# A change to a kernel

A Trainium2 kernel in Tile for eight cores. Each change is traced through the code before it is run; then its result is given, and at the end why.

## The inputs

The reference program's inputs, by name, type and shape, before any split over the cores:

~~~text
x: bfloat16 [32, 512, 512]
adj: bfloat16 [32, 512, 512]
L0_gnn_Wq: bfloat16 [512, 512]
L0_gnn_bq: bfloat16 [512]
L0_gnn_Wk: bfloat16 [512, 512]
L0_gnn_bk: bfloat16 [512]
L0_gnn_Wv: bfloat16 [512, 512]
L0_gnn_bv: bfloat16 [512]
L0_gnn_Wo: bfloat16 [512, 512]
L0_gnn_bo: bfloat16 [512]
L0_gnn_gamma: bfloat16 [512]
L0_gnn_beta: bfloat16 [512]
L1_gnn_fc_w: bfloat16 [512, 512]
L1_gnn_fc_b: bfloat16 [512]
L1_gnn_q_w: bfloat16 [1, 512]
L1_gnn_q_b: bfloat16 [1]
L1_gnn_k_w: bfloat16 [1, 512]
L1_gnn_k_b: bfloat16 [1]
~~~

## The kernel

This version passes the check below.

~~~python
import itertools
import concourse.bass as bass
import concourse.tile as tile
from concourse import mybir
from concourse.libnrt import PhysicalAddress, get_dma_mask_from_physical
from concourse.masks import make_identity
from concourse.replica_groups import logical_to_physical_core_id
F32 = mybir.dt.float32
BF = mybir.dt.bfloat16
AF = mybir.ActivationFunctionType
ALU = mybir.AluOpType
PSUM = bass.MemoryType.PSUM
NB, N, D, H, DK = 4, 512, 512, 8, 64
LN_EPS, ADJ_MIN, NEG, SLOPE = 1e-5, 1e-8, 1e9, 0.01
CORE = ("core_a", "core_b", "hbm")
def input_shard_spec():
    return {"x": (CORE, None, None), "adj": (CORE, None, None)}
def kernel(tc, ins, outs):
    nc = tc.nc
    out = outs[0]
    recv = [nc.dram_tensor(f"recv{i}", [8, 128, D], BF) for i in range(4 * NB)]
    with (
        tc.sbuf_pool(name="const", bufs=1) as cp,
        tc.sbuf_pool(name="io", bufs=3) as iop,
        tc.sbuf_pool(name="l0", bufs=2) as l0,
        tc.sbuf_pool(name="obp", bufs=6) as obp,
        tc.sbuf_pool(name="l1", bufs=2) as l1,
        tc.sbuf_pool(name="hp", bufs=1) as hpool,
        tc.sbuf_pool(name="ep", bufs=2) as ep,
        tc.sbuf_pool(name="mm", bufs=2) as mmp,
        tc.sbuf_pool(name="small", bufs=2) as sp,
        tc.tile_pool(name="psqk", bufs=2, space=PSUM) as psqk,
        tc.tile_pool(name="pspv", bufs=1, space=PSUM) as pspv,
        tc.tile_pool(name="psm", bufs=3, space=PSUM) as psm,
        tc.collective(replica_groups=[list(range(8))], shared_outs=[r[:, :, :] for r in recv], sems=4 * NB) as cc,
    ):
        nc.scalar.preload_act_table_set("natural_log_exp_and_others")
        pid = nc.sync.partition_id()
        warm = cp.tile([128, 512], BF, name="warm")
        nc.vector.memset(warm[:], 0.0)
        wps = psqk.tile([128, 2, 512], F32, name="qk")
        for _ in range(12):
            nc.tensor.matmul(wps[:, 0, :], warm[:, 0:128], warm[:], start=True, stop=True)
        ident = cp.tile([128, 128], BF, name="ident")
        make_identity(nc, ident[:])
        def load_x(b):
            xs = iop.tile([128, 4, D], BF, name="xs")
            nc.sync.dma_start(out=xs[:], in_=ins["x"][b].rearrange("(t p) d -> p t d", p=128))
            return xs
        def load_a(b):
            aj = iop.tile([128, 4, N], BF, name="aj")
            nc.sync.dma_start(out=aj[:], in_=ins["adj"][b].rearrange("(t p) d -> p t d", p=128))
            return aj
        def load_w(name, tag):
            w = l1.tile([128, 4, D], BF, name=tag)
            nc.sync.dma_start(out=w[:], in_=ins[name][:, :].rearrange("(t p) d -> p t d", p=128))
            return w
        def col_bias(src, name):
            t = cp.tile([128, 4], BF, name="cb_" + name)
            nc.sync.dma_start(out=t[:], in_=src.rearrange("(t p) -> p t", p=128))
            return t
        def row_bc(src, name):
            t = cp.tile([128, src.shape[0]], BF, name="rb_" + name)
            nc.sync.dma_start(out=t[:], in_=src.unsqueeze(0).broadcast_to([128, src.shape[0]]))
            return t
        def tr_chunk(pool, src, dst, j2, post=None):
            ps = pool.tile([128, 2, 512], BF, name="ps")
            for jj in range(2):
                for i in range(4):
                    j = 2 * j2 + jj
                    nc.tensor.transpose(ps[:, jj, i * 128:(i + 1) * 128], src[:, i, j * 128:(j + 1) * 128], ident[:])
            o = dst[:, 2 * j2:2 * j2 + 2, :]
            if post is None:
                nc.vector.tensor_copy(o, ps[:])
            else:
                post(o, ps[:], 2 * j2)
        def mm4(ps, lhs, rhs):
            for c in range(4):
                nc.tensor.matmul(ps, lhs(c), rhs(c), start=c == 0, stop=c == 3)
        wT = {}
        C = {}
        B = [dict() for _ in range(NB)]
        def prep_w(pool, key, w, post=None):
            t = cp.tile([128, 4, D], BF, name="T_" + key)
            wT[key] = t
            for j2 in range(2):
                tr_chunk(pool, w, t, j2, post)
                yield
        def proj(b, pool):
            s = B[b]
            s["xT"] = l0.tile([128, 4, N], BF, name="xT")
            for j2 in range(2):
                tr_chunk(pool, s["xs"], s["xT"], j2)
                yield
            s["qT"] = l0.tile([128, 4, N], BF, name="qT")
            s["kT"] = l0.tile([128, 4, N], BF, name="kT")
            s["V"] = V = l0.tile([128, 4, H, DK + 1], BF, name="V")
            nc.gpsimd.memset(V[:, :, :, DK:DK + 1], 1.0)
            s["ajT"] = l0.tile([128, 4, N], BF, name="ajT")
            def qk(o):
                for (w, dst, bias) in (("q", s["qT"], C["bq8"]), ("k", s["kT"], C["bkf"])):
                    ps = pool.tile([128, 512], F32, name="ps")
                    mm4(ps[:], lambda c: wT[w][:, c, o * 128:(o + 1) * 128], lambda c: s["xT"][:, c, :])
                    nc.scalar.activation(dst[:, o, :], ps[:], AF.Identity, bias=bias[:, o:o + 1])
                    yield
            yield from qk(0)
            for j2 in range(2):
                tr_chunk(pool, s["aj"], s["ajT"], j2, post=lambda o, i, j: nc.vector.tensor_scalar_max(o, i, ADJ_MIN))
                yield
            for t in range(4):
                ps = pool.tile([128, 512], F32, name="ps")
                mm4(ps[:], lambda c: s["xT"][:, c, t * 128:(t + 1) * 128], lambda c: wT["v"][:, c, :])
                nc.scalar.copy(V[:, t, :, 0:DK], ps[:].rearrange("p (h d) -> p h d", h=H))
                yield
            for o in range(1, 4):
                yield from qk(o)
        def attention(b):
            s = B[b]
            s["OT"] = OT = l0.tile([128, 4, N], BF, name="OT")
            s["r"] = rall = sp.tile([128, H, 4], F32, name="rall")
            def pvs(hp, E):
                O = l0.tile([128, 4, 128], BF, name="O")
                for e in range(2):
                    h = 2 * hp + e
                    pv = pspv.tile([128, 4, DK + 1], F32, name="pv")
                    for qt in range(4):
                        for kt in range(4):
                            nc.tensor.matmul(pv[:, qt, :], E[:, kt, e, qt * 128:(qt + 1) * 128], s["V"][:, kt, h, :], start=kt == 0, stop=kt == 3)
                        if qt == 1:
                            yield
                    nc.vector.reciprocal(rall[:, h, :], pv[:, :, DK])
                    nc.vector.tensor_tensor(O[:, :, e * DK:(e + 1) * DK], pv[:, :, 0:DK],
                                            rall[:, h, :].unsqueeze(2).broadcast_to([128, 4, DK]), ALU.mult)
                    yield
                ps = psm.tile([128, 512], BF, name="ps")
                for t in range(4):
                    nc.tensor.transpose(ps[:, t * 128:(t + 1) * 128], O[:, t, :], ident[:])
                nc.vector.tensor_copy(OT[:, hp, :], ps[:])
                yield
            prev = iter(())
            for hp in range(4):
                E = ep.tile([128, 4, 2, N], BF, name="E")
                for kt in range(4):
                    ps = psqk.tile([128, 2, 512], F32, name="qk")
                    for e in range(2):
                        r = slice(64 * e, 64 * e + 64)
                        nc.tensor.matmul(ps[:, e, :], s["kT"][r, hp, kt * 128:(kt + 1) * 128], s["qT"][r, hp, :], start=True, stop=True)
                    nc.scalar.activation(E[:, kt], ps[:], AF.Exp)
                    nc.vector.tensor_tensor(E[:, kt], E[:, kt], s["ajT"][:, kt, :].unsqueeze(1).broadcast_to([128, 2, N]), ALU.mult)
                    next(prev, None)
                    yield
                old, prev = prev, pvs(hp, E)
                for _ in old:
                    pass
            for _ in prev:
                yield
        def route(src, dst):
            a, d = logical_to_physical_core_id(src), logical_to_physical_core_id(dst)
            return get_dma_mask_from_physical(a, d), d
        def send(dst, src, sem):
            for arm in tc.SwitchCoreId([mybir.EngineType.Pool], n=128):
                rank, base = arm.logical % 8, arm.logical - arm.logical % 8
                mask, d = route(arm.logical, base)
                pa = PhysicalAddress.from_phys(d, node_id=arm.node_id_4)
                cc.remote_dma(dst[rank, :, :], src, remote_sem=sem, pid=pa.pnc, routing_id=pa.rid, dma_engine_mask=mask)
                if rank == 0:
                    inc = sum(bin(route(base + r, base)[0]).count("1") for r in range(8))
                    cc.wait_inc(sem, inc, acquire=[dst[:, :, :]])
        def post_a(b, pool):
            s = B[b]
            OT = s["OT"]
            pl = pool.tile([128, 4, 4], F32, name="ps")
            for t in range(4):
                for c in range(8):
                    src = OT if c < 4 else s["xT"]
                    nc.tensor.matmul(pl[:, t, :], src[:, c % 4, t * 128:(t + 1) * 128], C["wv"][:, c, :], start=c == 0, stop=c == 7)
            qk1 = sp.tile([128, 4, 2], F32, name="qk1")
            nc.vector.tensor_tensor(qk1[:], pl[:, :, 0:2], C["hc"][:].unsqueeze(1).broadcast_to([128, 4, 2]), ALU.add)
            nc.vector.tensor_tensor(qk1[:], pl[:, :, 2:4], qk1[:], ALU.add)
            yield
            hh = hpool.tile([128, 4, D], F32, name="hh")
            st = sp.tile([128, 4, 6], F32, name="st")
            mv = sp.tile([128, 4, 2], F32, name="mv")
            for t in range(4):
                xe = mmp.tile([128, D], F32, name="xe")
                nc.gpsimd.tensor_tensor(xe[:], s["xs"][:, t, :], C["boe"][:], ALU.add)
                ps = pool.tile([128, 512], F32, name="ps")
                mm4(ps[:], lambda c: OT[:, c, t * 128:(t + 1) * 128], lambda c: wT["o"][:, c, :])
                nc.vector.tensor_tensor(hh[:, t, :], ps[:], xe[:], ALU.add)
                nc.vector.bn_stats(st[:, t, :], hh[:, t, :])
                nc.vector.bn_aggr(mv[:, t, :], st[:, t, :])
                yield
            rstd = sp.tile([128, 4], F32, name="rstd")
            nc.vector.tensor_scalar_add(rstd[:], mv[:, :, 1], LN_EPS)
            nc.scalar.activation(rstd[:], rstd[:], AF.Ln)
            nc.scalar.activation(rstd[:], rstd[:], AF.Exp, scale=-0.5)
            nmr = sp.tile([128, 4], F32, name="nmr")
            nc.vector.tensor_tensor(qk1[:], qk1[:], rstd[:].unsqueeze(2).broadcast_to([128, 4, 2]), ALU.mult)
            nc.vector.tensor_tensor(qk1[:], qk1[:], C["cst"][:].unsqueeze(1).broadcast_to([128, 4, 2]), ALU.add)
            kh = sp.tile([128, 2, 4], BF, name="kh")
            nc.vector.tensor_copy(kh[:, 0, :], qk1[:, :, 1])
            nc.vector.tensor_tensor(kh[:, 1, :], qk1[:, :, 1], kh[:, 0, :], ALU.subtract)
            nc.vector.scalar_tensor_tensor(nmr[:], mv[:, :, 0], -1.0, rstd[:], ALU.mult, ALU.mult)
            yield
            kb = pool.tile([128, 512], F32, name="ps")
            for t in range(4):
                for i in range(2):
                    nc.tensor.matmul(kb[:, t * 128:(t + 1) * 128], kh[:, i, t:t + 1].broadcast_to([128, 128]), ident[:], start=i == 0, stop=i == 1)
            kbs = hpool.tile([128, N], F32, name="kbs")
            nc.scalar.copy(kbs[:], kb[:])
            s["z"] = z = l1.tile([128, 4, D], BF, name="z")
            s["rs"] = rs = l1.tile([128, 4, D], BF, name="rs")
            s["A"] = A = l1.tile([128, 4, N], BF, name="A")
            mx = sp.tile([128, 4], F32, name="mx")
            nm = sp.tile([128, 4], F32, name="nm")
            ss = sp.tile([128, 4], F32, name="ss")
            s["rr"] = rr = sp.tile([128, 4], F32, name="rr")
            yield
            for t in range(4):
                tm = mmp.tile([128, N], F32, name="tm")
                nc.gpsimd.tensor_scalar(tm[:], s["aj"][:, t, :], -1.0, NEG, ALU.add, ALU.mult)
                kq = mmp.tile([128, N], F32, name="kq")
                nc.scalar.activation(kq[:], kbs[:], AF.Identity, bias=qk1[:, t, 0:1])
                m = mmp.tile([128, N], F32, name="m")
                nc.vector.tensor_tensor_reduce(m[:], kq[:], tm[:], -1.0, 3.0e38, ALU.add, ALU.min, mx[:, t:t + 1])
                nc.vector.scalar_tensor_tensor(nm[:, t:t + 1], mx[:, t:t + 1], SLOPE, mx[:, t:t + 1], ALU.mult, ALU.min)
                nc.vector.scalar_tensor_tensor(m[:], m[:], SLOPE, m[:], ALU.mult, ALU.min)
                nc.scalar.activation(A[:, t, :], m[:], AF.Exp, bias=nm[:, t:t + 1], scale=-1.0, accum_out=ss[:, t:t + 1])
                nc.scalar.activation(z[:, t, :], hh[:, t, :], AF.Identity, bias=nmr[:, t:t + 1], scale=rstd[:, t:t + 1])
                nc.gpsimd.tensor_tensor(rs[:, t, :], z[:, t, :], C["gam"][:], ALU.mult)
                nc.gpsimd.tensor_tensor(rs[:, t, :], rs[:, t, :], C["c0"][:], ALU.add)
                nc.vector.reciprocal(rr[:, t:t + 1], ss[:, t:t + 1])
                yield
        def post_b(b, pool):
            s = B[b]
            z, rs, A, rr = s["z"], s["rs"], s["A"], s["rr"]
            AT, GT = {}, {}
            def tr(t):
                ps = pool.tile([128, 4, 128], BF, name="ps")
                for c in range(4):
                    nc.tensor.transpose(ps[:, c, :], A[:, t, c * 128:(c + 1) * 128], ident[:])
                AT[t] = l0.tile([128, 4, 128], BF, name="AT")
                nc.vector.tensor_copy(AT[t][:], ps[:])
            def gt(t):
                ps = pool.tile([128, 4, 128], F32, name="ps")
                for hc in range(4):
                    mm4(ps[:, hc, :], lambda c: z[:, c, hc * 128:(hc + 1) * 128], lambda c: AT[t][:, c, :])
                GT[t] = l0.tile([128, 4, 128], BF, name="GT")
                nc.scalar.copy(GT[t][:], ps[:])
            def fin(t):
                ps = pool.tile([128, 512], F32, name="ps")
                mm4(ps[:], lambda c: GT[t][:, c, :], lambda c: wT["f"][:, c, :])
                ob = obp.tile([128, D], BF, name="ob")
                nc.vector.scalar_tensor_tensor(ob[:], ps[:], rr[:, t:t + 1], rs[:, t, :], ALU.mult, ALU.add)
                sl = slice(t * 128, (t + 1) * 128)
                send(recv[4 * b + t], ob[:], cc.sems[4 * b + t])
                nc.sync.dma_start(out=out[:, :, :].rearrange("(r b) n d -> r b n d", b=NB)[:, b, sl, :], in_=recv[4 * b + t][:, :, :], cond=pid == 0)
            for k in range(6):
                if k < 4:
                    tr(k)
                    yield
                if 1 <= k <= 4:
                    gt(k - 1)
                    yield
                if k >= 2:
                    fin(k - 2)
                    yield
        def late_prep(pool):
            act_copy = lambda o, i, j: nc.scalar.copy(o, i)
            yield from prep_w(pool, "o", C["won"], act_copy)
            yield from prep_w(pool, "f0", C["wfn"], act_copy)
            gcf = cp.tile([128, 4], F32, name="gcf")
            nc.vector.tensor_copy(gcf[:], C["gc"][:])
            wT["f"] = cp.tile([128, 4, D], BF, name="T_f")
            for c in range(4):
                nc.gpsimd.tensor_scalar(wT["f"][:, c, :], wT["f0"][:, c, :], gcf[:, c:c + 1], 0.0, ALU.mult, ALU.add)
            ones = cp.tile([128, 1], BF, name="ones")
            nc.vector.memset(ones[:], 1.0)
            wgb = l1.tile([128, 2, D], F32, name="rs")
            msum = cp.tile([128, 2], F32, name="msum")
            for i, nm in enumerate(("q", "k")):
                ps = pool.tile([128, 512], F32, name="ps")
                mm4(ps[:], lambda c: C["w1" + nm][:, c:c + 1].broadcast_to([128, 128]), lambda c: C["wfn"][:, c, :])
                nc.vector.scalar_tensor_tensor(wgb[:, i, :], ps[:], 1.0, C["gam"][:], ALU.mult, ALU.mult, accum_out=msum[:, i:i + 1])
                yield
            C["boe"] = boe = cp.tile([128, D], F32, name="boe")
            ps = pool.tile([128, 512], F32, name="ps")
            mm4(ps[:], lambda c: C["bv"][:, c:c + 1].broadcast_to([128, 128]), lambda c: wT["o"][:, c, :])
            nc.vector.tensor_tensor(boe[:], ps[:], C["bo"][:], ALU.add)
            yield
            c1 = mmp.tile([128, D], F32, name="m")
            ps = pool.tile([128, 512], F32, name="ps")
            mm4(ps[:], lambda c: C["btc"][:, c:c + 1].broadcast_to([128, 128]), lambda c: wT["f0"][:, c, :])
            nc.vector.tensor_tensor(c1[:], ps[:], C["fcb"][:], ALU.add)
            C["c0"] = c0 = cp.tile([128, D], F32, name="c0")
            nc.gpsimd.tensor_tensor(c0[:], c1[:], C["bet"][:], ALU.add)
            nc.vector.tensor_scalar_mul(msum[:], msum[:], 1.0 / D)
            wgh = l1.tile([128, 2, 2, D], BF, name="A")
            for i in range(2):
                nc.gpsimd.tensor_tensor(wgb[:, i, :], wgb[:, i, :], msum[:, i:i + 1].broadcast_to([128, D]), ALU.subtract)
                nc.gpsimd.tensor_copy(wgh[:, 0, i], wgb[:, i, :])
                nc.gpsimd.tensor_tensor(wgh[:, 1, i], wgb[:, i, :], wgh[:, 0, i], ALU.subtract)
            yield
            yield
            C["wv"] = wv = cp.tile([128, 8, 4], BF, name="wv")
            C["hc"] = hc = cp.tile([128, 2], F32, name="hc")
            C["cst"] = cst = cp.tile([128, 2], F32, name="cst")
            for i, nm in enumerate(("q", "k")):
                junk = mmp.tile([128, D], F32, name="kq")
                nc.vector.scalar_tensor_tensor(junk[:], C["wr" + nm][:], 1.0, c1[:], ALU.mult, ALU.mult, accum_out=cst[:, i:i + 1])
                nc.vector.tensor_tensor(cst[:, i:i + 1], cst[:, i:i + 1], C["b1" + nm][:], ALU.add)
                yield
                junk = mmp.tile([128, D], F32, name="kq")
                nc.vector.scalar_tensor_tensor(junk[:], wgb[:, i, :], 1.0, boe[:], ALU.mult, ALU.mult, accum_out=hc[:, i:i + 1])
                yield
            for _ in range(3):
                yield
            ps = pool.tile([128, 4, 4], F32, name="ps")
            for c in range(4):
                for v in range(4):
                    nc.tensor.matmul(ps[:, c, v:v + 1], wgh[0:1, v // 2, v % 2, c * 128:(c + 1) * 128], ones[0:1, :], start=True, stop=True)
            nc.vector.tensor_copy(wv[:, 4:8, :], ps[:])
            yield
            yield
            yield
            ps = pool.tile([128, 4, 2], F32, name="ps")
            for c in range(4):
                for n in range(8):
                    o, hl = n // 2, n % 2
                    nc.tensor.matmul(ps[:, c, :], C["won"][:, o, c * 128:(c + 1) * 128], wv[:, 4 + o, 2 * hl:2 * hl + 2], start=n == 0, stop=n == 7)
            nc.vector.tensor_copy(wv[:, 0:4, 0:2], ps[:])
            nc.vector.tensor_tensor(wv[:, 0:4, 2:4], ps[:], wv[:, 0:4, 0:2], ALU.subtract)
            yield
        def interleave(main, fillers, steps=20):
            fillers = [[g, n, 0] for g, n in fillers]
            for k, _ in enumerate(main):
                for f in fillers:
                    while f[2] < (k + 1) * f[1] / steps:
                        next(f[0], None)
                        f[2] += 1
            for f in fillers:
                for _ in f[0]:
                    pass
        B[0]["xs"] = load_x(0)
        wqn = load_w("L0_gnn_Wq", "A")
        wkn = load_w("L0_gnn_Wk", "A")
        bq = col_bias(ins["L0_gnn_bq"][:], "bq")
        bk = col_bias(ins["L0_gnn_bk"][:], "bk")
        B[0]["aj"] = load_a(0)
        wvn = load_w("L0_gnn_Wv", "z")
        C["bq8"] = cp.tile([128, 4], F32, name="bq8")
        nc.vector.tensor_scalar_mul(C["bq8"][:], bq[:], 0.125)
        C["bkf"] = cp.tile([128, 4], F32, name="bkf")
        nc.vector.tensor_copy(C["bkf"][:], bk[:])
        C["won"] = load_w("L0_gnn_Wo", "z")
        C["wfn"] = load_w("L1_gnn_fc_w", "rs")
        C["bv"] = col_bias(ins["L0_gnn_bv"][:], "bv")
        C["gc"] = col_bias(ins["L0_gnn_gamma"][:], "gc")
        C["btc"] = col_bias(ins["L0_gnn_beta"][:], "btc")
        C["bo"] = row_bc(ins["L0_gnn_bo"][:], "bo")
        C["gam"] = row_bc(ins["L0_gnn_gamma"][:], "gam")
        C["bet"] = row_bc(ins["L0_gnn_beta"][:], "bet")
        C["fcb"] = row_bc(ins["L1_gnn_fc_b"][:], "fcb")
        for nm in ("q", "k"):
            C["w1" + nm] = col_bias(ins[f"L1_gnn_{nm}_w"][0], "w1" + nm)
            C["wr" + nm] = row_bc(ins[f"L1_gnn_{nm}_w"][0], "wr" + nm)
            C["b1" + nm] = row_bc(ins[f"L1_gnn_{nm}_b"][:], "b1" + nm)
        def load(b):
            if b < NB:
                B[b]["xs"] = load_x(b)
                B[b]["aj"] = load_a(b)
        def chain(*gens):
            for g in gens:
                yield from g
        with tc.manual_schedule(engines={mybir.EngineType.PE}):
            pj = proj(0, psm)
            next(pj)
            next(pj)
            for _ in prep_w(psm, "q", wqn, lambda o, i, j: nc.vector.tensor_scalar_mul(o, i, 0.125)):
                pass
            for _ in prep_w(psm, "k", wkn):
                pass
            for _ in range(4):
                next(pj)
            for _ in prep_w(psm, "v", wvn):
                pass
            load(1)
            load(2)
            for b in range(NB):
                if b == 1:
                    load(3)
                fill = [(pj, 36 if b == 0 else 11)]
                if b == 0:
                    fill.append((late_prep(psm), 20))
                else:
                    fill.append((chain(post_a(b - 1, psm), post_b(b - 1, psm)), 23))
                if b + 1 < NB:
                    pj = proj(b + 1, psm)
                    fill.append((itertools.islice(pj, 10), 10))
                interleave(attention(b), fill)
            for _ in chain(post_a(NB - 1, psm), post_b(NB - 1, psm)):
                pass
~~~

## The check

Each version is built for the chip and then run in the instruction-level simulator with its race detector on. The run must end, and the outputs must be finite and agree with the reference within bounds. A version can fail by a data race, a semaphore race, a deadlock, NaN or inf, wrong values, a read of memory that it has not written, or a refusal by the build. The simulator fills memory that was never written with NaN and refuses most reads of bytes that still belong to an earlier tile. Tile gives a tile its slot at its first write; tiles of one tag take their slots in the order in which the code first writes them, while other ready work may be reordered; a deadlock over slots is found when the kernel is built. The race detector takes semaphore waits and drains, with what follows from them, as order. Queue order serves between TensorE's matmuls and transposes, except in the row-tile case below; on another engine it does not order a compute instruction's write after an earlier compute instruction's read, whatever the distance. It also counts as data races, when nothing orders them, two engines on one PSUM bank and 32-partition quadrant, reads included; two matmuls from different row tiles of one tiling mode into one bank and quadrant; and two Pool instructions in which different Q7 cores both read or both write the same 16 partitions, the cores being counted from each operand's start partition. A wait on an engine's compute instruction covers its earlier compute instructions. Most reads of SBUF or PSUM bytes last written under another tensor's name are refused, padding included.

## Change 1, to the kernel above

~~~diff
--- before.py
+++ after.py
@@ -26,7 +26,7 @@
         tc.sbuf_pool(name="obp", bufs=6) as obp,
         tc.sbuf_pool(name="l1", bufs=2) as l1,
         tc.sbuf_pool(name="hp", bufs=1) as hpool,
-        tc.sbuf_pool(name="ep", bufs=2) as ep,
+        tc.sbuf_pool(name="ep", bufs=3) as ep,
         tc.sbuf_pool(name="mm", bufs=2) as mmp,
         tc.sbuf_pool(name="small", bufs=2) as sp,
         tc.tile_pool(name="psqk", bufs=2, space=PSUM) as psqk,
@@ -88,7 +88,7 @@
                 yield
         def proj(b, pool):
             s = B[b]
-            s["xT"] = l0.tile([128, 4, N], BF, name="xT")
+            s["xT"] = iop.tile([128, 4, N], BF, name="xT")
             for j2 in range(2):
                 tr_chunk(pool, s["xs"], s["xT"], j2)
                 yield
@@ -114,46 +114,52 @@
                 yield
             for o in range(1, 4):
                 yield from qk(o)
-        def attention(b):
-            s = B[b]
-            s["OT"] = OT = l0.tile([128, 4, N], BF, name="OT")
-            s["r"] = rall = sp.tile([128, H, 4], F32, name="rall")
-            def pvs(hp, E):
-                O = l0.tile([128, 4, 128], BF, name="O")
-                for e in range(2):
-                    h = 2 * hp + e
-                    pv = pspv.tile([128, 4, DK + 1], F32, name="pv")
-                    for qt in range(4):
-                        for kt in range(4):
-                            nc.tensor.matmul(pv[:, qt, :], E[:, kt, e, qt * 128:(qt + 1) * 128], s["V"][:, kt, h, :], start=kt == 0, stop=kt == 3)
-                        if qt == 1:
-                            yield
-                    nc.vector.reciprocal(rall[:, h, :], pv[:, :, DK])
-                    nc.vector.tensor_tensor(O[:, :, e * DK:(e + 1) * DK], pv[:, :, 0:DK],
-                                            rall[:, h, :].unsqueeze(2).broadcast_to([128, 4, DK]), ALU.mult)
-                    yield
-                ps = psm.tile([128, 512], BF, name="ps")
-                for t in range(4):
-                    nc.tensor.transpose(ps[:, t * 128:(t + 1) * 128], O[:, t, :], ident[:])
-                nc.vector.tensor_copy(OT[:, hp, :], ps[:])
-                yield
-            prev = iter(())
-            for hp in range(4):
-                E = ep.tile([128, 4, 2, N], BF, name="E")
+        def pv_half(b, hp, e, half):
+            s = B[b]
+            h = 2 * hp + e
+            E = s["E", hp]
+            if half == 0:
+                s["pv"] = pspv.tile([128, 4, DK + 1], F32, name="pv")
+                if e == 0:
+                    s["O", hp] = l0.tile([128, 4, 128], BF, name="O")
+            pv, O, rall = s["pv"], s["O", hp], s["r"]
+            for qt in (2 * half, 2 * half + 1):
                 for kt in range(4):
-                    ps = psqk.tile([128, 2, 512], F32, name="qk")
-                    for e in range(2):
-                        r = slice(64 * e, 64 * e + 64)
-                        nc.tensor.matmul(ps[:, e, :], s["kT"][r, hp, kt * 128:(kt + 1) * 128], s["qT"][r, hp, :], start=True, stop=True)
-                    nc.scalar.activation(E[:, kt], ps[:], AF.Exp)
-                    nc.vector.tensor_tensor(E[:, kt], E[:, kt], s["ajT"][:, kt, :].unsqueeze(1).broadcast_to([128, 2, N]), ALU.mult)
-                    next(prev, None)
-                    yield
-                old, prev = prev, pvs(hp, E)
-                for _ in old:
-                    pass
-            for _ in prev:
-                yield
+                    nc.tensor.matmul(pv[:, qt, :], E[:, kt, e, qt * 128:(qt + 1) * 128], s["V"][:, kt, h, :], start=kt == 0, stop=kt == 3)
+            if half == 1:
+                nc.vector.reciprocal(rall[:, h, :], pv[:, :, DK])
+                nc.vector.tensor_tensor(O[:, :, e * DK:(e + 1) * DK], pv[:, :, 0:DK],
+                                        rall[:, h, :].unsqueeze(2).broadcast_to([128, 4, DK]), ALU.mult)
+        def out_tr(b, hp):
+            s = B[b]
+            if hp == 0:
+                s["OT"] = l0.tile([128, 4, N], BF, name="OT")
+            ps = psm.tile([128, 512], BF, name="ps")
+            for t in range(4):
+                nc.tensor.transpose(ps[:, t * 128:(t + 1) * 128], s["O", hp][:, t, :], ident[:])
+            nc.vector.tensor_copy(s["OT"][:, hp, :], ps[:])
+        def scores(b, hp, kt):
+            s = B[b]
+            if hp == 0 and kt == 0:
+                s["r"] = sp.tile([128, H, 4], F32, name="rall")
+            if kt == 0:
+                s["E", hp] = ep.tile([128, 4, 2, N], BF, name="E")
+            E = s["E", hp]
+            ps = psqk.tile([128, 2, 512], F32, name="qk")
+            for e in range(2):
+                r = slice(64 * e, 64 * e + 64)
+                nc.tensor.matmul(ps[:, e, :], s["kT"][r, hp, kt * 128:(kt + 1) * 128], s["qT"][r, hp, :], start=True, stop=True)
+            nc.scalar.activation(E[:, kt], ps[:], AF.Exp)
+            nc.vector.tensor_tensor(E[:, kt], E[:, kt], s["ajT"][:, kt, :].unsqueeze(1).broadcast_to([128, 2, N]), ALU.mult)
+        def attention_step(g):
+            if g < 16 * NB:
+                scores(g // 16, g // 4 % 4, g % 4)
+            if 0 <= g - 5 < 16 * NB:
+                u = g - 5
+                pv_half(u // 16, u // 4 % 4, u // 2 % 2, u % 2)
+            if g >= 10 and (g - 10) % 4 == 0 and (g - 10) // 4 < 4 * NB:
+                u = (g - 10) // 4
+                out_tr(u // 4, u % 4)
         def route(src, dst):
             a, d = logical_to_physical_core_id(src), logical_to_physical_core_id(dst)
             return get_dma_mask_from_physical(a, d), d
@@ -181,6 +187,10 @@
             hh = hpool.tile([128, 4, D], F32, name="hh")
             st = sp.tile([128, 4, 6], F32, name="st")
             mv = sp.tile([128, 4, 2], F32, name="mv")
+            rstd = sp.tile([128, 4], F32, name="rstd")
+            nmr = sp.tile([128, 4], F32, name="nmr")
+            s["z"] = z = l1.tile([128, 4, D], BF, name="z")
+            s["rs"] = rs = l1.tile([128, 4, D], BF, name="rs")
             for t in range(4):
                 xe = mmp.tile([128, D], F32, name="xe")
                 nc.gpsimd.tensor_tensor(xe[:], s["xs"][:, t, :], C["boe"][:], ALU.add)
@@ -189,18 +199,19 @@
                 nc.vector.tensor_tensor(hh[:, t, :], ps[:], xe[:], ALU.add)
                 nc.vector.bn_stats(st[:, t, :], hh[:, t, :])
                 nc.vector.bn_aggr(mv[:, t, :], st[:, t, :])
-                yield
-            rstd = sp.tile([128, 4], F32, name="rstd")
-            nc.vector.tensor_scalar_add(rstd[:], mv[:, :, 1], LN_EPS)
-            nc.scalar.activation(rstd[:], rstd[:], AF.Ln)
-            nc.scalar.activation(rstd[:], rstd[:], AF.Exp, scale=-0.5)
-            nmr = sp.tile([128, 4], F32, name="nmr")
+                nc.gpsimd.tensor_scalar(rstd[:, t:t + 1], mv[:, t, 1:2], LN_EPS, -0.5, ALU.add, ALU.pow)
+                nc.vector.scalar_tensor_tensor(nmr[:, t:t + 1], mv[:, t, 0:1], -1.0, rstd[:, t:t + 1], ALU.mult, ALU.mult)
+                nc.scalar.activation(z[:, t, :], hh[:, t, :], AF.Identity, bias=nmr[:, t:t + 1], scale=rstd[:, t:t + 1])
+                nc.gpsimd.tensor_tensor(rs[:, t, :], z[:, t, :], C["gam"][:], ALU.mult)
+                nc.gpsimd.tensor_tensor(rs[:, t, :], rs[:, t, :], C["c0"][:], ALU.add)
+                yield
             nc.vector.tensor_tensor(qk1[:], qk1[:], rstd[:].unsqueeze(2).broadcast_to([128, 4, 2]), ALU.mult)
             nc.vector.tensor_tensor(qk1[:], qk1[:], C["cst"][:].unsqueeze(1).broadcast_to([128, 4, 2]), ALU.add)
             kh = sp.tile([128, 2, 4], BF, name="kh")
             nc.vector.tensor_copy(kh[:, 0, :], qk1[:, :, 1])
             nc.vector.tensor_tensor(kh[:, 1, :], qk1[:, :, 1], kh[:, 0, :], ALU.subtract)
-            nc.vector.scalar_tensor_tensor(nmr[:], mv[:, :, 0], -1.0, rstd[:], ALU.mult, ALU.mult)
+            yield
+            yield
             yield
             kb = pool.tile([128, 512], F32, name="ps")
             for t in range(4):
@@ -208,8 +219,6 @@
                     nc.tensor.matmul(kb[:, t * 128:(t + 1) * 128], kh[:, i, t:t + 1].broadcast_to([128, 128]), ident[:], start=i == 0, stop=i == 1)
             kbs = hpool.tile([128, N], F32, name="kbs")
             nc.scalar.copy(kbs[:], kb[:])
-            s["z"] = z = l1.tile([128, 4, D], BF, name="z")
-            s["rs"] = rs = l1.tile([128, 4, D], BF, name="rs")
             s["A"] = A = l1.tile([128, 4, N], BF, name="A")
             mx = sp.tile([128, 4], F32, name="mx")
             nm = sp.tile([128, 4], F32, name="nm")
@@ -226,9 +235,6 @@
                 nc.vector.scalar_tensor_tensor(nm[:, t:t + 1], mx[:, t:t + 1], SLOPE, mx[:, t:t + 1], ALU.mult, ALU.min)
                 nc.vector.scalar_tensor_tensor(m[:], m[:], SLOPE, m[:], ALU.mult, ALU.min)
                 nc.scalar.activation(A[:, t, :], m[:], AF.Exp, bias=nm[:, t:t + 1], scale=-1.0, accum_out=ss[:, t:t + 1])
-                nc.scalar.activation(z[:, t, :], hh[:, t, :], AF.Identity, bias=nmr[:, t:t + 1], scale=rstd[:, t:t + 1])
-                nc.gpsimd.tensor_tensor(rs[:, t, :], z[:, t, :], C["gam"][:], ALU.mult)
-                nc.gpsimd.tensor_tensor(rs[:, t, :], rs[:, t, :], C["c0"][:], ALU.add)
                 nc.vector.reciprocal(rr[:, t:t + 1], ss[:, t:t + 1])
                 yield
         def post_b(b, pool):
@@ -331,16 +337,6 @@
             nc.vector.tensor_copy(wv[:, 0:4, 0:2], ps[:])
             nc.vector.tensor_tensor(wv[:, 0:4, 2:4], ps[:], wv[:, 0:4, 0:2], ALU.subtract)
             yield
-        def interleave(main, fillers, steps=20):
-            fillers = [[g, n, 0] for g, n in fillers]
-            for k, _ in enumerate(main):
-                for f in fillers:
-                    while f[2] < (k + 1) * f[1] / steps:
-                        next(f[0], None)
-                        f[2] += 1
-            for f in fillers:
-                for _ in f[0]:
-                    pass
         B[0]["xs"] = load_x(0)
         wqn = load_w("L0_gnn_Wq", "A")
         wkn = load_w("L0_gnn_Wk", "A")
@@ -386,17 +382,27 @@
                 pass
             load(1)
             load(2)
+            streams = []
+            def stream(gen, start, stop, count):
+                streams.append([gen, start, stop, count, 0])
+            stream(pj, 0, 6, 10)
+            stream(late_prep(psm), 2, 20, 20)
+            for b in range(1, NB):
+                pj = proj(b, psm)
+                stream(itertools.islice(pj, 10), 16 * b - 14, 16 * b - 1, 10)
+                stream(pj, 16 * b, 16 * b + 11, 6)
             for b in range(NB):
-                if b == 1:
+                stream(chain(post_a(b, psm), post_b(b, psm)), 16 * b + 23, 16 * b + (38 if b < 2 else 35), 25)
+            for g in range(16 * NB + 7):
+                attention_step(g)
+                for st in streams:
+                    gen, start, stop, count, done = st
+                    want = min(count, -(-(g + 1 - start) * count // (stop - start)))
+                    while st[4] < want:
+                        next(gen, None)
+                        st[4] += 1
+                if g == 16:
                     load(3)
-                fill = [(pj, 36 if b == 0 else 11)]
-                if b == 0:
-                    fill.append((late_prep(psm), 20))
-                else:
-                    fill.append((chain(post_a(b - 1, psm), post_b(b - 1, psm)), 23))
-                if b + 1 < NB:
-                    pj = proj(b + 1, psm)
-                    fill.append((itertools.islice(pj, 10), 10))
-                interleave(attention(b), fill)
-            for _ in chain(post_a(NB - 1, psm), post_b(NB - 1, psm)):
-                pass
+            for st in streams:
+                for _ in st[0]:
+                    pass
~~~

### Trace

1. Hunks in order.
 - `ep` goes from 2 to 3 bufs (tag E, 8192 B per slot).
 - `xT` moves from `l0` (2 slots) to `iop` (3 slots, 4096 B each).
 - The `attention` generator becomes `pv_half`, `out_tr`, `scores` and `attention_step(g)`. This touches E, O, OT, rall, pv (one bank), tag qk (two slots of two banks) and psm.
 - `post_a` creates rstd, nmr, z and rs earlier. It computes rstd per `t` on Pool with `ALU.add, ALU.pow`, moves the z and rs work into the `hh` loop, and adds two bare yields.
 - `interleave` is removed.
 - The driver becomes `streams` with 71 steps, and `load(3)` is called at g == 16.
 - Collective semaphores are not edited.

2. Space. Growth is 8192 + 4096 = 12288 B.
 - `const`: six T tiles 24576, warm 1024, ident 256, six rows 6144, boe and c0 4096, small ones about 700; about 36800.
 - `io`: 9 x 4096 = 36864.
 - `l0`: qT, kT, ajT, OT 32768, V 2 x 4160 = 8320, O/AT/GT 6144; 47232.
 - `obp` 6144, `l1` 24576, `hp` 10240, `ep` 24576, `mm` 16384, `small` about 1100.
 - The sum is near 203900 B. The Trainium skill's SBUF page gives about 208 KiB usable (212992 B), so roughly 9 KB stays free.
 - PSUM is unchanged: 4 + 1 + 3 = 8 banks.

3. Does `scores` find its operands for b = 0? `proj` yields 2 (xT), 2 (qk 0), 2 (ajT), 4 (V), 6 (qk 1 to 3), 16 in all. Six are consumed before the loop, so `qT`/`kT` chunk 0 and both halves of ajT exist at g = 0. `stream(pj, 0, 6, 10)` wants ceil((g+1)*10/6): 2, 4, 5, 7, 9, 10. V is complete after g = 1, and the first `pv_half` comes at g = 5. Chunk 1 needs the sixth next, reached at g = 3; `scores(0, 1, 0)` runs at g = 4. This holds.

4. Later batches. The first slice runs from 16b-14 to 16b-1, ten yields, finished by g = 16b-2. `islice(pj, 10)` takes exactly ten items, so the second stream resumes at `qk(1)`. Its wants from g = 16b are 1, 2, 2, 3, 3, 4, 4, 5, 5, 6, 6. Chunk 1 is ready after 16b+1 (needed 16b+4), chunk 2 after 16b+5 (needed 16b+8), chunk 3 after 16b+9 (needed 16b+12). Before a start the want is zero or negative, so nothing is pulled early.

5. Does `pv_half` read an E that is still being written? With k = 4b + hp, E k is produced at g = 4k to 4k+3 and read at g = 4k+5 to 4k+8. E k+3 first writes at 4k+12, after the release. `s["O", hp]` is set when e and half are both 0. Its first write is at 4k+6, `out_tr` reads it at 4k+10, and O k+2 is written at 4k+14; two slots serve. rall is created at `hp == 0 and kt == 0`, five steps before use. `s["pv"]` is replaced only at half 0, and the single pv slot waits for DVE readers that need no later PE work.

6. Last trips: pv u = 63 falls at g = 68, `out_tr` u = 15 at g = 70, and the range ends at 70. No half or transpose is lost. OT of batch b is complete at g = 16b+22, and `post_a(b)` starts at 16b+23. For b = 3 the start is 71, so the final drain runs it. `OT = s["OT"]` is evaluated on the first `next`, hence after its creation.

7. Could PE order and slots form a cycle?
 - qT and kT of b+2 are first written about g = 16b+20, and their predecessors are last read at 16b+15.
 - V of b is last read by `pv_half` at 16b+20. The memset of V b+2 is traced in the same step, but `attention_step(g)` runs before the streams.
 - xT of b is read in `post_a` at 16b+23, while xT b+2 starts at 16b+18, so two slots would have cycled. Three exist, and xT b+3 starts at 16b+34.
 - OT of b+2 starts at 16b+42; OT b is read until about 16b+25.

8. `load(3)` is traced at g = 16 while xs 0 and aj 0 still have later readers. Is that a cycle? xs 0 is last read near g = 25, and aj 0 near g = 30 in the `tm` lines. PE first needs xs 3 at g = 34 and aj 3 some steps later. The readers of aj 0 wait on kb and older PE work only, so the DMAs can be held and then go.

9. Late preparation yields 2+2+2+1+1+1+4+3+3+1 = 20, matching its count, and ends at g = 19. wv, hc, cst, boe and c0 all exist by g = 23. Tag z goes wvn, won, z0, z1: z1 takes won's slot after `late_prep` has read it. Tag rs goes wfn, wgb, rs0, rs1, and tag A goes wqn, wkn, wgh, A0; every predecessor is finished earlier in the trace.

10. `post_a` now yields 1+4+3+1+4 = 13 and `post_b` 12, matching 25. Is hh read before it is written? Per t, `hh[:, t, :]` is written by DVE, then bn_stats, bn_aggr, rstd, nmr and z follow, each reading column t only. z, rs and rstd are whole before `qk1` or `post_b` reads them. hh has one slot, and its last reader is the z activation, which needs no later PE work.

11. New Pool instruction: `nc.gpsimd.tensor_scalar(rstd[:, t:t+1], mv[:, t, 1:2], LN_EPS, -0.5, ALU.add, ALU.pow)`. Both operands are SBUF fp32 starting at partition 0, so the ban on Pool touching PSUM is respected and the cores split alike. The value is (var + eps)^-0.5, equal to exp(-0.5 ln(var + eps)), with a positive base. Whether Pool accepts pow the Trainium skill does not say; this point stays open. Cross-engine reads of mv and rstd are ordinary tile dependencies, which Tile synchronises.

12. Psm sharing: AT and GT have two slots. `tr(k)` needs `gt(k-2)`, issued in iteration k-1; `gt(k-1)` needs `fin(k-3)`, also issued in iteration k-1. ob has six slots, and each batch's four sends come in the same order on every core. `send` and its `wait_inc` are unedited, one semaphore per chunk, so no new increment can meet a wait.

13. PSUM conflicts: the two row tiles in `scores` write `ps[:, 0, :]` and `ps[:, 1, :]`, which are separate 2 KiB banks. Slot reuse waits for Exp.

14. Weighing. No ordering, slot or coverage fault was found. The riskiest new access is xT living past `proj(b+2)`, closed by `s["xT"] = iop.tile(...)` with three slots; the remaining uncertainty is pow on Pool. The forecast is a pass.

Verdict before the run: it passes the check (chance of passing: 82 in 100).

### Result

The version was refused by the build.

~~~text
AssertionError: tensor_scalar on nc.gpsimd: op0=add and op1=pow must each be one of bypass, add, subtract, mult, max, min, is_equal, is_gt, is_ge, is_le, is_lt, the Pool engine's TENSOR_SCALAR op set (neuron-cc: NCC_IXCG966 "Instruction engine check failed (Pool)"; a bit-vector op pair is a Vector-engine-only form there, NCC_IBIR766). not_equal and the bit-vector ops run on nc.vector.tensor_scalar; divide, pow, mod and abs_max on neither engine's tensor_scalar
~~~

## Trying a fix

The message refuses op1=pow in `nc.gpsimd.tensor_scalar(rstd[:, t:t + 1], mv[:, t, 1:2], LN_EPS, -0.5, ALU.add, ALU.pow)`, the line the change added to the `hh` loop of `post_a`. Step 11 left this point open. op0=add is in Pool's listed set; pow is not, and the message adds that neither engine's tensor_scalar takes it, so moving the line to Vector does not help. The other printed Pool `tensor_scalar` lines use only add and mult. A repair must supply (var + 1e-5)^-0.5 for column t before `nmr` and `z` read it. The removed Vector add, Ln and Exp with scale -0.5 do that per column, under the already preloaded `natural_log_exp_and_others` set, and keep the early z and rs work.

~~~diff
--- before.py
+++ after.py
@@ -200,5 +200,7 @@
                 nc.vector.bn_stats(st[:, t, :], hh[:, t, :])
                 nc.vector.bn_aggr(mv[:, t, :], st[:, t, :])
-                nc.gpsimd.tensor_scalar(rstd[:, t:t + 1], mv[:, t, 1:2], LN_EPS, -0.5, ALU.add, ALU.pow)
+                nc.vector.tensor_scalar_add(rstd[:, t:t + 1], mv[:, t, 1:2], LN_EPS)
+                nc.scalar.activation(rstd[:, t:t + 1], rstd[:, t:t + 1], AF.Ln)
+                nc.scalar.activation(rstd[:, t:t + 1], rstd[:, t:t + 1], AF.Exp, scale=-0.5)
                 nc.vector.scalar_tensor_tensor(nmr[:, t:t + 1], mv[:, t, 0:1], -1.0, rstd[:, t:t + 1], ALU.mult, ALU.mult)
                 nc.scalar.activation(z[:, t, :], hh[:, t, :], AF.Identity, bias=nmr[:, t:t + 1], scale=rstd[:, t:t + 1])
~~~

The three operations are the ones the passing kernel used, now on [128, 1] columns, so the refused pair is gone. No tile, slot, semaphore or PE instruction is added, and the space total stays. The chain needs only column t of `mv`, so it adds no wait on later PE work. The remaining risk is a scheduling or slot fault in the new 71-step driver that the refusal hid; the recounted lifetimes show none, so a pass is likely. Chance of passing: 88 in 100.

The patched version passed the check.

The patched version passed, which confirms that the `pow` line was the only thing the build refused and that nothing behind it fails the check; it was not run on a chip. The patch cures the fault. It gives up the change's move of the `rstd` arithmetic to Pool: Vector and ScalarE do it again, once per column. The early `z` and `rs` work, the extra slots and the 71-step driver stay.

## Why change 1 failed

The rule comes from the build's message: both ops of a Pool `tensor_scalar` must belong to that instruction's own set. The assertion looks at the op pair alone and is raised while the kernel is built, so slots, order and values play no part. Before the change, Vector did the addition and ScalarE, the engine that the Trainium skill's ScalarE page names for transcendentals, did the `AF.Ln` and `AF.Exp`.

On a chip. The build refuses this version, so no program exists and nothing reaches a chip.

The trace in hindsight. Step 14 went wrong. Step 11 had quoted the deciding line, checked memory, start partition and arithmetic, and left acceptance of the op open; step 14 still forecast a pass and ranked the lifetime of `xT` as the riskiest new access. The diff itself gave a warning: it removed a working `AF.Ln` and `AF.Exp` pair for an op that appears nowhere else in the kernel, whose other Pool `tensor_scalar` calls use only add and mult. An op with no such precedent is a large doubt, not a small remainder.

The refused build could not test the slot and order arguments of steps 3 to 10. The patched version keeps those lines, apart from the one that computes `rstd`, and its pass bears out their conclusion that the new schedule is free of deadlocks and races. The count in step 2 also holds: the pools add up to about 203900 B.

To carry over. When a change moves arithmetic to a Pool `tensor_scalar`, check each ALU op against that instruction's accepted set; an op such as `pow`, used nowhere else in the passing kernel and not known to be accepted there, should weigh heavily against a pass.
